# A change to a kernel

A Trainium2 kernel in raw Bass. Each change is traced through the code before it is run; then its result is given, and at the end why.

## The inputs

From the reference program:

~~~python
kernel_name = 'mk_gnn_ffn_d1_gnn_r8_e90bd3'
~~~

The reference program's inputs, by name, type and shape:

~~~text
x: float32 [1250, 512]
src: int32 [20000]
dst: int32 [20000]
L0_gnn_W_self: float32 [512, 512]
L0_gnn_b_self: float32 [512]
L0_gnn_W_neigh: float32 [512, 512]
L0_gnn_b_neigh: float32 [512]
L0_gnn_ln_gamma: float32 [512]
L0_gnn_ln_beta: float32 [512]
L0_ffn_router_w: float32 [64, 512]
L0_ffn_w1: float32 [256, 512]
L0_ffn_b1: float32 [256]
L0_ffn_w2: float32 [512, 256]
L0_ffn_b2: float32 [512]
~~~

## The kernel

This version passes the check below.

~~~python
import numpy as np
import concourse.bass as bass
from concourse import mybir
from contextlib import ExitStack
N_NODES, N_EDGES, DIM, FFN, EXPERTS, CAPACITY = 1250, 20000, 512, 256, 64, 512
LN_EPS = 1e-5
ROWS = 125
TILES = N_NODES // ROWS
PAIRS = TILES // 2
KC = DIM // 128
FC = FFN // 128
GROUP = 25
GROUPS = N_NODES // GROUP
PER_TILE = ROWS // GROUP
FIFTHS = 5
FIFTH = N_NODES // FIFTHS
ALIGN = 16
WINDOW = 512
WCHUNKS = WINDOW // 128
STARTS = N_EDGES // ALIGN - WINDOW // ALIGN + 1
SAMPLES = N_EDGES // ALIGN // ROWS
ECHUNKS = -(-N_EDGES // 128)
EFULL = N_EDGES // 128
SH, SW, SG, SF = 64.0, 256.0, 64.0, 16.0
def gnn_ffn(nc, x, windows, src, dst, w_neigh_t, w_self_t, b_neigh, b_self, gamma, beta,
            router_t, w1_t, b1, w2_t, b2, out):
    f32, f16, i32, u32 = mybir.dt.float32, mybir.dt.float16, mybir.dt.int32, mybir.dt.uint32
    ALU, ACT, AX = mybir.AluOpType, mybir.ActivationFunctionType, mybir.AxisListType
    with ExitStack() as ctx:
        def sb(name, shape, dt=f32):
            return ctx.enter_context(nc.sbuf_tensor(name, shape, dt))
        def bank(name):
            return ctx.enter_context(nc.psum_tensor(name, [128, 512], f32))
        def sem(name):
            return ctx.enter_context(nc.semaphore(name))
        x_all = sb("x_all", [ROWS, TILES, DIM])
        h_all = sb("h_all", [ROWS, TILES, DIM])
        s_all = sb("s_all", [ROWS, TILES, DIM])
        g_hi = sb("g_hi", [ROWS, TILES, DIM], f16)
        g_lo = sb("g_lo", [ROWS, TILES, DIM], f16)
        adj_flat = sb("adj", [ROWS, TILES * N_NODES], f16)
        adj = adj_flat[:, :].rearrange("p (t n) -> p t n", t=TILES)
        wn_raw = sb("wn_raw", [128, KC, DIM])
        ws_raw = sb("ws_raw", [128, KC, DIM])
        w1_raw = sb("w1_raw", [128, KC, FFN])
        wr_raw = sb("wr_raw", [128, KC, EXPERTS])
        w2_raw = sb("w2_raw", [128, FC, DIM])
        wn_hi, wn_lo = sb("wn_hi", [128, KC, DIM], f16), sb("wn_lo", [128, KC, DIM], f16)
        ws_hi, ws_lo = sb("ws_hi", [128, KC, DIM], f16), sb("ws_lo", [128, KC, DIM], f16)
        w1_hi, w1_lo = sb("w1_hi", [128, KC, FFN], f16), sb("w1_lo", [128, KC, FFN], f16)
        wr_hi, wr_lo = sb("wr_hi", [128, KC, EXPERTS], f16), sb("wr_lo", [128, KC, EXPERTS], f16)
        w2_hi, w2_lo = sb("w2_hi", [128, FC, DIM], f16), sb("w2_lo", [128, FC, DIM], f16)
        bneigh = sb("bneigh", [ROWS, DIM])
        bself = sb("bself", [ROWS, DIM])
        gam = sb("gam", [ROWS, DIM])
        bet = sb("bet", [ROWS, DIM])
        b2_bc = sb("b2_bc", [ROWS, DIM])
        b1_col = sb("b1_col", [128, FC])
        ident = sb("ident", [128, 128])
        iota = sb("iota", [128, N_NODES + 1], f16)
        earlier = sb("earlier", [ROWS, ROWS], f16)
        ones = sb("ones", [ROWS, ROWS], f16)
        onesf = sb("onesf", [128, 1])
        minus_half = sb("minus_half", [ROWS, 2])
        dst_all = sb("dst_all", [ROWS, N_EDGES // ROWS], i32)
        samples = sb("samples", [ROWS, SAMPLES])
        bounds = sb("bounds", [ROWS, GROUPS])
        below_sum = sb("below_sum", [ROWS, GROUPS])
        start_f = sb("start_f", [GROUPS, 1])
        start_u = sb("start_u", [GROUPS, 1], u32)
        base_col = sb("base_col", [GROUPS, 1])
        n_valid = sb("n_valid", [GROUPS, 1])
        missed = sb("missed", [1, 1], i32)
        key_col = sb("key_col", [128, 2, WCHUNKS, GROUPS])
        hot_row_flat = sb("hot_row", [128, PER_TILE * WCHUNKS * ROWS], f16)
        hot_col_flat = sb("hot_col", [128, PER_TILE * WCHUNKS * FIFTH], f16)
        hot_row = hot_row_flat[:, :].rearrange("p (q c r) -> p q c r", q=PER_TILE, c=WCHUNKS)
        hot_col = hot_col_flat[:, :].rearrange("p (q c r) -> p q c r", q=PER_TILE, c=WCHUNKS)
        count_stage = sb("count_stage", [ROWS, PER_TILE, FIFTH], f16)
        stats = sb("stats", [ROWS, 2, 6])
        mv = sb("mv", [ROWS, 2, 2])
        rstd = sb("rstd", [ROWS, 2, 1])
        ve = sb("ve", [ROWS, 2, 1])
        hT_hi, hT_lo = sb("hT_hi", [128, 2, KC, ROWS], f16), sb("hT_lo", [128, 2, KC, ROWS], f16)
        g_f = sb("g_f", [ROWS, 2, DIM])
        stats1, mv1 = sb("stats1", [ROWS, 2, 6]), sb("mv1", [ROWS, 2, 2])
        stats2, mv2 = sb("stats2", [ROWS, 2, 6]), sb("mv2", [ROWS, 2, 2])
        ve1, rstd1 = sb("ve1", [ROWS, 2, 1]), sb("rstd1", [ROWS, 2, 1])
        ve2, rstd2 = sb("ve2", [ROWS, 2, 1]), sb("rstd2", [ROWS, 2, 1])
        deg = sb("deg", [ROWS, 2, 1])
        inv_deg = sb("inv_deg", [ROWS, 2, 1])
        relu_in = wn_raw[0:ROWS, 0:2, :]
        x1 = wn_raw[0:ROWS, 2:4, :]
        n1 = ws_raw[0:ROWS, 0:2, :]
        n1g = ws_raw[0:ROWS, 2:4, :]
        xn = g_f[:, :, :]
        xT_hi, xT_lo = sb("xT_hi", [128, KC, 2, ROWS], f16), sb("xT_lo", [128, KC, 2, ROWS], f16)
        scratch = adj_flat[0:GROUPS, :]
        def edge_words(first, rows, dt):
            part = scratch[:, 2 * WINDOW * first:2 * WINDOW * (first + rows)].bitcast(dt)
            return part.rearrange("p (a b) -> p a b", a=rows) if rows > 1 else part
        win_i = edge_words(0, 2, i32).rearrange("p a b -> p (a b)")
        win = edge_words(2, 2, f32)
        keys = edge_words(4, 2, f32)
        below = adj_flat[:, 18 * WINDOW:18 * WINDOW + 2 * GROUPS * SAMPLES].bitcast(f32).rearrange(
            "p (g s) -> p g s", g=GROUPS)
        local, valid, fifth = edge_words(6, 1, f32), edge_words(7, 1, f32), edge_words(8, 1, f32)
        hot_words = hot_row_flat[:, :]
        hid = hot_words[:, 0:4 * FC * ROWS].bitcast(f32).rearrange("p (f n) -> p f n", f=FC)
        hid_hi = hot_words[:, 4 * FC * ROWS:6 * FC * ROWS].rearrange("p (f n) -> p f n", f=FC)
        hid_lo = hot_words[:, 6 * FC * ROWS:8 * FC * ROWS].rearrange("p (f n) -> p f n", f=FC)
        logits = sb("logits", [ROWS, 2, EXPERTS])
        top = sb("top", [ROWS, 2])
        shifted = sb("shifted", [ROWS, 2, EXPERTS])
        expd = sb("expd", [ROWS, 2, EXPERTS])
        esum = sb("esum", [ROWS, 2])
        rsum = sb("rsum", [ROWS, 2])
        probs = sb("probs", [ROWS, 2, EXPERTS])
        best = sb("best", [ROWS, 2, 8])
        best_at = sb("best_at", [ROWS, 2, 8], u32)
        best_f = sb("best_f", [ROWS, 2, 8])
        first_hot = sb("first_hot", [ROWS, 2, EXPERTS], f16)
        chosen = sb("chosen", [ROWS, 2, EXPERTS], f16)
        chosen_sum = sb("chosen_sum", [ROWS, EXPERTS], f16)
        chosen_p = sb("chosen_p", [ROWS, 2, EXPERTS])
        kept_p = sb("kept_p", [ROWS, 2, EXPERTS])
        gate = sb("gate", [ROWS, 2, 1])
        gate_s = sb("gate_s", [ROWS, 2, 1])
        hot_words = hot_col_flat[0:ROWS, :]
        b2g = hot_words[:, 0:4 * DIM].bitcast(f32).rearrange("p (u n) -> p u n", u=2)
        x2b = hot_words[:, 4 * DIM:8 * DIM].bitcast(f32).rearrange("p (u n) -> p u n", u=2)
        p_T, p_G, p_S, p_A0, p_A1, p_R, p_D, p_P = [bank(n) for n in
            ("p_T", "p_G", "p_S", "p_A0", "p_A1", "p_R", "p_D", "p_P")]
        p_A = [p_A0, p_A1]
        p_N = [p_G, p_S]
        p_H, p_Y = p_A0, p_A1
        dst_in, win_in, bias_in, w1_in, wr_in, w2_in, wn_in, ws_in = [sem(n) for n in
            ("dst_in", "win_in", "bias_in", "w1_in", "wr_in", "w2_in", "wn_in", "ws_in")]
        x_in = [sem(f"x_in{t}") for t in range(TILES)]
        const_step, const_done = sem("const_step"), sem("const_done")
        below_done, start_counted, start_done = sem("below_done"), sem("start_counted"), sem("start_done")
        keys_done, keys_turned, key_cols_done = sem("keys_done"), sem("keys_turned"), sem("key_cols_done")
        missed_counted, missed_done = sem("missed_counted"), sem("missed_done")
        w_hi_done, w_lo_done = sem("w_hi_done"), sem("w_lo_done")
        dve_step, pool_step = sem("dve_step"), sem("pool_step")
        var_done, rstd_done, h_done, xb_done = sem("var_done"), sem("rstd_done"), sem("h_done"), sem("xb_done")
        hT_made, hT_hi_done, hT_lo_done = sem("hT_made"), sem("hT_hi_done"), sem("hT_lo_done")
        g_made, g_f_done, g_hi_done, g_lo_done = sem("g_made"), sem("g_f_done"), sem("g_hi_done"), sem("g_lo_done")
        s_made, s_raw_done, s_done = sem("s_made"), sem("s_raw_done"), sem("s_done")
        hot_done, counts_made, counts_staged = sem("hot_done"), sem("counts_made"), sem("counts_staged")
        counts_moved = [sem(f"counts_moved{q}") for q in range(PER_TILE)]
        neigh_made, deg_read, neigh_read = sem("neigh_made"), sem("deg_read"), sem("neigh_read")
        var1_done, rstd1_done, n1_done, x2_done = sem("var1_done"), sem("rstd1_done"), sem("n1_done"), sem("x2_done")
        var2_done, rstd2_done, xn_done = sem("var2_done"), sem("rstd2_done"), sem("xn_done")
        xT_made, xT_hi_done, xT_lo_done = sem("xT_made"), sem("xT_hi_done"), sem("xT_lo_done")
        logits_made, logits_read, shifted_done, exp_done = (sem("logits_made"), sem("logits_read"),
                                                           sem("shifted_done"), sem("exp_done"))
        chosen_done, sum_done, pos_made, gate_done = sem("chosen_done"), sem("sum_done"), sem("pos_made"), sem("gate_done")
        hid_made, gelu_done, hid_done = sem("hid_made"), sem("gelu_done"), sem("hid_done")
        y_made, x2b_done, out_done, stored = sem("y_made"), sem("x2b_done"), sem("out_done"), sem("stored")
        block = ctx.enter_context(nc.Block())
        @block.sync
        def _(sp):
            sp.dma_start(dst_all[:, :], dst.rearrange("(p k) -> p k", p=ROWS)).then_inc(dst_in, 16)
            def load_x(t):
                sp.dma_start(x_all[:, t, :], x[t * ROWS:(t + 1) * ROWS, :]).then_inc(x_in[t], 16)
            load_x(0)
            sp.dma_start(wn_raw[:, :, :], w_neigh_t.rearrange("(k p) n -> p k n", p=128)).then_inc(wn_in, 16)
            load_x(1)
            sp.dma_start(ws_raw[:, :, :], w_self_t.rearrange("(k p) n -> p k n", p=128)).then_inc(ws_in, 16)
            load_x(2)
            for row, to in ((b_neigh, bneigh), (b_self, bself), (beta, bet), (gamma, gam), (b2, b2_bc)):
                sp.dma_start(to[:, :], row.partition_broadcast(ROWS)).then_inc(bias_in, 16)
            for t in range(3, 5):
                load_x(t)
            sp.dma_start(w1_raw[:, :, :], w1_t.rearrange("(k p) n -> p k n", p=128)).then_inc(w1_in, 16)
            sp.dma_start(wr_raw[:, :, :], router_t.rearrange("(k p) n -> p k n", p=128)).then_inc(wr_in, 16)
            sp.dma_start(w2_raw[:, :, :], w2_t.rearrange("(k p) n -> p k n", p=128)).then_inc(w2_in, 16)
            sp.dma_start(b1_col[:, :], b1[:, :]).then_inc(w1_in, 16)
            for t in range(5, TILES):
                load_x(t)
            for t in range(TILES):
                for q in range(PER_TILE):
                    sp.wait_ge(counts_staged, PER_TILE * t + q + 1)
                    for f in range(FIFTHS):
                        sp.dma_start(adj[GROUP * q:GROUP * (q + 1), t, FIFTH * f:FIFTH * (f + 1)],
                                     count_stage[GROUP * f:GROUP * (f + 1), q, :]).then_inc(counts_moved[q], 16)
            for i in range(TILES):
                sp.wait_ge(out_done, i + 1)
                sp.dma_start(out[i * ROWS:(i + 1) * ROWS, :], s_all[:, i, :]).then_inc(stored, 16)
            sp.wait_ge(stored, 16 * TILES)
        @block.gpsimd
        def _(pool):
            steps = [0]
            def chain(ins):
                steps[0] += 1
                ins.then_inc(pool_step, 1)
                pool.wait_ge(pool_step, steps[0])
            pool.iota(bounds[:, :], [[GROUP, GROUPS]], base=0, channel_multiplier=0,
                      allow_small_or_imprecise_dtypes=True).then_inc(const_done, 1)
            pool.memset(minus_half[:, :], -0.5).then_inc(const_done, 1)
            pool.memset(onesf[:, :], 1.0).then_inc(const_done, 1)
            chain(pool.memset(ident[:, :], 0.0))
            pool.affine_select(out=ident[:, :], in_=ident[:, :], compare_op=ALU.not_equal, fill=1.0, base=0,
                               pattern=[[-1, 128]], channel_multiplier=1).then_inc(const_done, 1)
            pool.iota(base_col[:, :], [[0, 1]], base=0, channel_multiplier=GROUP,
                      allow_small_or_imprecise_dtypes=True).then_inc(const_done, 1)
            pool.wait_ge(const_done, 5)
            def inv_std(var_sem, rstd_sem, mean_var, v_e, r, t):
                pool.wait_ge(var_sem, t + 1)
                chain(pool.tensor_scalar(v_e[:, t % 2, :], mean_var[:, t % 2, 1:2], LN_EPS, None, ALU.add))
                pool.tensor_tensor(r[:, t % 2, :], v_e[:, t % 2, :], minus_half[:, 0:1], ALU.pow).then_inc(rstd_sem, 1)
            inv_std(var_done, rstd_done, mv, ve, rstd, 0)
            pool.iota(iota[:, :], [[1, N_NODES + 1]], base=0, channel_multiplier=0,
                      allow_small_or_imprecise_dtypes=True).then_inc(const_done, 1)
            pool.wait_ge(start_done, 1)
            pool.indirect_dma_start(win_i, None, windows[:, :],
                                    bass.IndirectOffsetOnAxis(start_u[:, 0:1], 0)).then_inc(win_in, 16)
            inv_std(var_done, rstd_done, mv, ve, rstd, 1)
            chain(pool.memset(ones[:, :], 1.0))
            pool.affine_select(out=earlier[:, :], in_=ones[:, :], compare_op=ALU.is_gt, fill=0.0, base=0,
                               pattern=[[1, ROWS]], channel_multiplier=-1).then_inc(const_done, 1)
            pool.memset(chosen_sum[:, :], 0.0).then_inc(const_done, 1)
            pool.wait_ge(bias_in, 80)
            for t in range(TILES):
                if t + 2 < TILES:
                    inv_std(var_done, rstd_done, mv, ve, rstd, t + 2)
                pool.wait_ge(h_done, t + 1)
                pool.tensor_tensor(x_all[:, t, :], x_all[:, t, :], bet[:, :], ALU.add).then_inc(xb_done, 1)
                pool.wait_ge(g_hi_done, t + 1)
                pool.tensor_tensor(g_lo[:, t, :], g_f[:, t % 2, :], g_hi[:, t, :], ALU.subtract).then_inc(g_lo_done, 1)
                pool.wait_ge(s_raw_done, t + 1)
                pool.tensor_tensor(s_all[:, t, :], s_all[:, t, :], bself[:, :], ALU.add).then_inc(s_done, 1)
            def gnn_out(i):
                pool.wait_ge(n1_done, i + 1)
                chain(pool.tensor_tensor(n1g[:, i % 2, :], n1[:, i % 2, :], gam[:, :], ALU.mult))
                pool.tensor_tensor(x_all[:, i, :], n1g[:, i % 2, :], x_all[:, i, :], ALU.add).then_inc(x2_done, 1)
            def gated_bias(i):
                pool.wait_ge(gate_done, i // 2 + 1)
                if i >= 2:
                    pool.wait_ge(out_done, i - 1)
                chain(pool.tensor_scalar(b2g[:, i % 2, :], b2_bc[:, :], gate[:, i % 2, :], None, ALU.mult))
                pool.tensor_tensor(x2b[:, i % 2, :], b2g[:, i % 2, :], x_all[:, i, :], ALU.add).then_inc(x2b_done, 1)
            for j in range(-1, PAIRS + 1):
                a = 2 * (j + 1)
                if j >= 1:
                    gated_bias(2 * j - 2)
                    gated_bias(2 * j - 1)
                if a < TILES:
                    for i in (a, a + 1):
                        inv_std(var1_done, rstd1_done, mv1, ve1, rstd1, i)
                        gnn_out(i)
                        inv_std(var2_done, rstd2_done, mv2, ve2, rstd2, i)
        @block.scalar
        def _(act):
            def split_hi(raw, hi, into):
                act.activation(hi[:], raw[:], ACT.Copy, scale=SW).then_inc(w_hi_done, 1)
            act.wait_ge(wn_in, 16)
            split_hi(wn_raw, wn_hi, 0)
            def stage_counts(g):
                t, q = divmod(g, PER_TILE)
                act.wait_ge(counts_made, g + 1)
                if t >= 1:
                    act.wait_ge(counts_moved[q], 16 * FIFTHS * t)
                act.activation(count_stage[:, q, :], p_A[g % 2][0:ROWS, 0:FIFTH], ACT.Copy).then_inc(counts_staged, 1)
            for t in range(TILES + 1):
                g0 = PER_TILE * (t - 1)
                if t < TILES:
                    act.wait_ge(hT_made, t + 1)
                    if t >= 2:
                        act.wait_ge(s_made, t - 1)
                    act.activation(hT_hi[:, t % 2, :, :], p_T[:, 0:KC * ROWS], ACT.Copy, scale=SH).then_inc(hT_hi_done, 1)
                if t == 0:
                    act.wait_ge(ws_in, 16)
                    split_hi(ws_raw, ws_hi, 1)
                if t >= 1:
                    stage_counts(g0)
                    stage_counts(g0 + 1)
                if t < TILES:
                    act.wait_ge(g_f_done, t + 1)
                    act.activation(g_hi[:, t, :], g_f[:, t % 2, :], ACT.Copy).then_inc(g_hi_done, 1)
                if t >= 1:
                    stage_counts(g0 + 2)
                    stage_counts(g0 + 3)
                if t < TILES:
                    act.wait_ge(s_made, t + 1)
                    act.activation(s_all[:, t, :], p_S[0:ROWS, :], ACT.Copy, scale=1.0 / (SH * SW)).then_inc(s_raw_done, 1)
                if t >= 1:
                    stage_counts(g0 + 4)
                if t == 2:
                    act.wait_ge(w1_in, 32)
                    split_hi(w1_raw, w1_hi, 2)
                if t == 3:
                    act.wait_ge(wr_in, 16)
                    split_hi(wr_raw, wr_hi, 3)
                if t == 4:
                    act.wait_ge(w2_in, 16)
                    split_hi(w2_raw, w2_hi, 4)
            for j in range(PAIRS):
                for i in (2 * j, 2 * j + 1):
                    act.wait_ge(xT_made, i + 1)
                    if j >= 1:
                        act.wait_ge(hid_made, j)
                    act.activation(xT_hi[:, :, i % 2, :], p_T[:, 0:KC * ROWS].rearrange("p (k n) -> p k n", k=KC),
                                   ACT.Copy, scale=SH).then_inc(xT_hi_done, 1)
                act.wait_ge(shifted_done, j + 1)
                act.activation(expd[:, :, :], shifted[:, :, :], ACT.Exp).then_inc(exp_done, 1)
                act.wait_ge(hid_made, j + 1)
                if j >= 1:
                    act.wait_ge(hid_done, j)
                for k in range(FC):
                    ins = act.activation(hid[:, k, :], p_H[:, 2 * ROWS * k:2 * ROWS * (k + 1)], ACT.Gelu,
                                         bias=b1_col[:, k:k + 1], scale=1.0 / (SH * SW))
                ins.then_inc(gelu_done, 1)
        @block.tensor
        def _(pe):
            def products(bank_ap, pairs_, n_chunks, made):
                for k in range(n_chunks):
                    for m, (a, b) in enumerate(pairs_):
                        ins = pe.matmul(bank_ap, a(k), b(k), start=(k == 0 and m == 0),
                                        stop=(k == n_chunks - 1 and m == len(pairs_) - 1))
                if made is not None:
                    ins.then_inc(made, 1)
            def turn_h(t):
                pe.wait_ge(h_done, t + 1)
                if t >= 1:
                    pe.wait_ge(hT_lo_done, t)
                for k in range(KC):
                    ins = pe.transpose(p_T[:, ROWS * k:ROWS * (k + 1)], h_all[:, t, 128 * k:128 * (k + 1)],
                                       ident[0:ROWS, 0:ROWS])
                ins.then_inc(hT_made, 1)
            def h_times(t, w_hi, w_lo, bank_, made):
                products(bank_[0:ROWS, :], [(lambda k: hT_hi[:, t % 2, k, :], lambda k: w_hi[:, k, :]),
                                            (lambda k: hT_hi[:, t % 2, k, :], lambda k: w_lo[:, k, :]),
                                            (lambda k: hT_lo[:, t % 2, k, :], lambda k: w_hi[:, k, :])], KC, made)
            def count(g):
                q = g % PER_TILE
                pe.wait_ge(hot_done, g + 1)
                if g >= 2:
                    pe.wait_ge(counts_staged, g - 1)
                for c in range(WCHUNKS):
                    ins = pe.matmul(p_A[g % 2][0:ROWS, 0:FIFTH], hot_row[:, q, c, :], hot_col[:, q, c, :],
                                    start=(c == 0), stop=(c == WCHUNKS - 1))
                ins.then_inc(counts_made, 1)
            pe.wait_ge(const_done, 5)
            pe.wait_ge(below_done, 1)
            pe.matmul(p_R[0:GROUPS, 0:1], below_sum[:, :], onesf[0:ROWS, :], start=True, stop=True).then_inc(start_counted, 1)
            for t in range(TILES + 1):
                g0 = PER_TILE * (t - 1)
                if t < TILES:
                    turn_h(t)
                if t >= 1:
                    count(g0)
                    count(g0 + 1)
                if t < TILES:
                    if t == 0:
                        pe.wait_ge(w_lo_done, 1)
                    pe.wait_ge(hT_lo_done, t + 1)
                    if t >= 1:
                        pe.wait_ge(g_f_done, t)
                    h_times(t, wn_hi, wn_lo, p_G, g_made)
                if t >= 1:
                    count(g0 + 2)
                    count(g0 + 3)
                if t < TILES:
                    if t == 0:
                        pe.wait_ge(w_lo_done, 2)
                    if t >= 1:
                        pe.wait_ge(s_raw_done, t)
                    h_times(t, ws_hi, ws_lo, p_S, s_made)
                if t >= 1:
                    count(g0 + 4)
                if t == 0:
                    pe.wait_ge(keys_done, 1)
                    for n in range(2 * WCHUNKS):
                        kind, c = divmod(n, WCHUNKS)
                        ins = pe.transpose(p_R[:, GROUPS * n:GROUPS * (n + 1)], keys[:, kind, 128 * c:128 * (c + 1)],
                                           ident[0:GROUPS, 0:GROUPS])
                    ins.then_inc(keys_turned, 1)
                    pe.matmul(p_D[0:1, 0:1], n_valid[:, :], onesf[0:GROUPS, :], start=True, stop=True).then_inc(missed_counted, 1)
            for q in range(PER_TILE):
                pe.wait_ge(counts_moved[q], 16 * FIFTHS * TILES)
            pe.wait_ge(g_lo_done, TILES)
            pe.wait_ge(w_lo_done, 5)
            pe.wait_ge(const_done, 8)
            pe.wait_ge(missed_done, 1)
            def neighbours(i):
                src_tile = slice(ROWS * i, ROWS * (i + 1))
                if i < 2:
                    pe.wait_ge(s_raw_done, TILES)
                else:
                    pe.wait_ge(neigh_read, i - 1)
                if i >= 1:
                    pe.wait_ge(deg_read, i)
                for b in range(TILES):
                    pe.matmul(p_N[i % 2][0:ROWS, :], adj[:, b, src_tile], g_hi[:, b, :], start=(b == 0), stop=False)
                    pe.matmul(p_N[i % 2][0:ROWS, :], adj[:, b, src_tile], g_lo[:, b, :], start=False, stop=(b == TILES - 1))
                    ins = pe.matmul(p_D[0:ROWS, i % 2:i % 2 + 1], adj[:, b, src_tile], ones[:, 0:1],
                                    start=(b == 0), stop=(b == TILES - 1))
                ins.then_inc(neigh_made, 1)
            def turn_xn(i):
                pe.wait_ge(xn_done, i + 1)
                if i >= 1:
                    pe.wait_ge(xT_lo_done, i)
                for k in range(KC):
                    ins = pe.transpose(p_T[:, ROWS * k:ROWS * (k + 1)], xn[:, i % 2, 128 * k:128 * (k + 1)],
                                       ident[0:ROWS, 0:ROWS])
                ins.then_inc(xT_made, 1)
            def route(j):
                pe.wait_ge(xT_lo_done, 2 * j + 2)
                if j >= 1:
                    pe.wait_ge(logits_read, j)
                for u in range(2):
                    products(p_R[0:ROWS, EXPERTS * u:EXPERTS * (u + 1)],
                             [(lambda k: xT_hi[:, k, u, :], lambda k: wr_hi[:, k, :]),
                              (lambda k: xT_hi[:, k, u, :], lambda k: wr_lo[:, k, :]),
                              (lambda k: xT_lo[:, k, u, :], lambda k: wr_hi[:, k, :])], KC,
                             logits_made if u == 1 else None)
            def hidden(j):
                if j >= 1:
                    pe.wait_ge(gelu_done, j)
                for f in range(FC):
                    cols = slice(128 * f, 128 * (f + 1))
                    products(p_H[:, 2 * ROWS * f:2 * ROWS * (f + 1)],
                             [(lambda k: w1_hi[:, k, cols], lambda k: xT_hi[:, k, :, :]),
                              (lambda k: w1_hi[:, k, cols], lambda k: xT_lo[:, k, :, :]),
                              (lambda k: w1_lo[:, k, cols], lambda k: xT_hi[:, k, :, :])], KC,
                             hid_made if f == FC - 1 else None)
            def positions(j):
                pe.wait_ge(chosen_done, j + 1)
                if j >= 1:
                    pe.wait_ge(sum_done, j)
                    pe.wait_ge(gate_done, j)
                for u in range(2):
                    to = p_P[0:ROWS, EXPERTS * u:EXPERTS * (u + 1)]
                    pe.matmul(to, ones[:, :], chosen_sum[:, :], start=True, stop=False)
                    if u == 1:
                        pe.matmul(to, ones[:, :], chosen[:, 0, :], start=False, stop=False)
                    ins = pe.matmul(to, earlier[:, :], chosen[:, u, :], start=False, stop=True)
                ins.then_inc(pos_made, 1)
            def ffn_out(i):
                u = i % 2
                pe.wait_ge(hid_done, i // 2 + 1)
                if i >= 1:
                    pe.wait_ge(out_done, i)
                tok = slice(ROWS * u, ROWS * (u + 1))
                products(p_Y[0:ROWS, :], [(lambda k: hid_hi[:, k, tok], lambda k: w2_hi[:, k, :]),
                                          (lambda k: hid_hi[:, k, tok], lambda k: w2_lo[:, k, :]),
                                          (lambda k: hid_lo[:, k, tok], lambda k: w2_hi[:, k, :])], FC, y_made)
            for j in range(-1, PAIRS + 1):
                a, b, c = 2 * (j + 1), 2 * j, 2 * (j - 1)
                if a < TILES:
                    neighbours(a)
                if c >= 0:
                    positions(j - 1)
                if 0 <= b < TILES:
                    turn_xn(b)
                if c >= 0:
                    ffn_out(c)
                if a < TILES:
                    neighbours(a + 1)
                if 0 <= b < TILES:
                    turn_xn(b + 1)
                if c >= 0:
                    ffn_out(c + 1)
                if 0 <= b < TILES:
                    route(j)
                    hidden(j)
        @block.vector
        def _(dve):
            steps = [0]
            def chain(ins):
                steps[0] += 1
                ins.then_inc(dve_step, 1)
                dve.wait_ge(dve_step, steps[0])
            def ts(o, i, s1, s2, op0, op1=None):
                return dve.tensor_scalar(o, i, s1, s2, op0) if op1 is None else dve.tensor_scalar(o, i, s1, s2, op0, op1)
            def stt(o, i0, s, i1, op0, op1):
                return dve.scalar_tensor_tensor(out=o, in0=i0, scalar=s, in1=i1, op0=op0, op1=op1)
            def statistics(src_ap, st, m, done):
                chain(dve.bn_stats(st, src_ap))
                dve.bn_aggr(m, st).then_inc(done, 1)
            def stats_x(t):
                dve.wait_ge(x_in[t], 16)
                if t >= 2:
                    dve.wait_ge(rstd_done, t - 1)
                    dve.wait_ge(h_done, t - 1)
                statistics(x_all[:, t, :], stats[:, t % 2, :], mv[:, t % 2, :], var_done)
            def norm_x(t):
                dve.wait_ge(var_done, t + 1)
                dve.wait_ge(rstd_done, t + 1)
                ts(h_all[:, t, :], x_all[:, t, :], mv[:, t % 2, 0:1], rstd[:, t % 2, :],
                   ALU.subtract, ALU.mult).then_inc(h_done, 1)
            def split_lo(raw, hi, lo, n):
                dve.wait_ge(w_hi_done, n + 1)
                stt(lo[:], raw[:], SW, hi[:], ALU.mult, ALU.subtract).then_inc(w_lo_done, 1)
            dve.wait_ge(dst_in, 16)
            dve.wait_ge(const_done, 5)
            chain(dve.tensor_copy(samples[:, :], dst_all[:, ::ALIGN]))
            chain(dve.tensor_tensor(below[:, :, :], samples[:, :].unsqueeze(1).broadcast_to([ROWS, GROUPS, SAMPLES]),
                                    bounds[:, :].unsqueeze(2).broadcast_to([ROWS, GROUPS, SAMPLES]), ALU.is_lt))
            dve.tensor_reduce(below_sum[:, :], below[:, :, :], AX.X, ALU.add).then_inc(below_done, 1)
            stats_x(0)
            dve.wait_ge(start_counted, 1)
            chain(ts(start_f[:, :], p_R[0:GROUPS, 0:1], -1.0, 0.0, ALU.add, ALU.max))
            ts(start_u[:, :], start_f[:, :], float(STARTS - 1), None, ALU.min).then_inc(start_done, 1)
            norm_x(0)
            split_lo(wn_raw, wn_hi, wn_lo, 0)
            stats_x(1)
            def edge_keys():
                g25 = base_col[:, 0:1]
                dve.wait_ge(win_in, 16)
                chain(dve.tensor_copy(win[:, :, :], win_i.rearrange("p (a b) -> p a b", a=2)))
                s_, d_ = win[:, 0, :], win[:, 1, :]
                chain(ts(local, d_, g25, None, ALU.subtract))
                chain(ts(valid, local, 0.0, None, ALU.is_ge))
                chain(stt(valid, local, float(GROUP), valid, ALU.is_lt, ALU.mult))
                chain(dve.tensor_reduce(n_valid[:, :], valid, AX.X, ALU.add))
                chain(ts(fifth, s_, float(FIFTH), None, ALU.is_ge))
                for f in range(2, FIFTHS):
                    chain(stt(fifth, s_, float(FIFTH * f), fifth, ALU.is_ge, ALU.add))
                chain(stt(keys[:, 1, :], fifth, -float(FIFTH), s_, ALU.mult, ALU.add))
                chain(stt(local, fifth, float(GROUP), local, ALU.mult, ALU.add))
                stt(keys[:, 0, :], local, 1.0, valid, ALU.add, ALU.mult).then_inc(keys_done, 1)
                dve.wait_ge(keys_turned, 1)
                dve.tensor_copy(key_col[:, :, :, :], p_R[:, 0:2 * WCHUNKS * GROUPS].rearrange(
                    "p (a c g) -> p a c g", a=2, c=WCHUNKS)).then_inc(key_cols_done, 1)
                dve.wait_ge(missed_counted, 1)
                ts(missed[:, :], p_D[0:1, 0:1], -1.0, float(N_EDGES), ALU.mult, ALU.add).then_inc(missed_done, 1)
                dve.wait_ge(key_cols_done, 1)
            def one_hots(g):
                q = g % PER_TILE
                if g >= PER_TILE:
                    dve.wait_ge(counts_made, g - PER_TILE + 1)
                for c in range(WCHUNKS):
                    ts(hot_row[:, q, c, :], iota[:, 1:1 + ROWS], key_col[:, 0, c, g:g + 1], None, ALU.is_equal)
                    ins = ts(hot_col[:, q, c, :], iota[:, 0:FIFTH], key_col[:, 1, c, g:g + 1], None, ALU.is_equal)
                ins.then_inc(hot_done, 1)
            for t in range(TILES):
                g0 = PER_TILE * t
                dve.wait_ge(hT_hi_done, t + 1)
                stt(hT_lo[:, t % 2, :, :].rearrange("p k n -> p (k n)"), p_T[:, 0:KC * ROWS], SH,
                    hT_hi[:, t % 2, :, :].rearrange("p k n -> p (k n)"), ALU.mult, ALU.subtract).then_inc(hT_lo_done, 1)
                if t == 0:
                    split_lo(ws_raw, ws_hi, ws_lo, 1)
                    dve.wait_ge(bias_in, 80)
                    chain(ts(bneigh[:, :], bneigh[:, :], SG, None, ALU.mult))
                else:
                    one_hots(g0)
                dve.wait_ge(g_made, t + 1)
                if t >= 2:
                    dve.wait_ge(g_lo_done, t - 1)
                stt(g_f[:, t % 2, :], p_G[0:ROWS, :], SG / (SH * SW), bneigh[:, :], ALU.mult, ALU.add).then_inc(g_f_done, 1)
                if t == 0:
                    norm_x(1)
                    stats_x(2)
                    edge_keys()
                    dve.wait_ge(const_done, 6)
                    one_hots(0)
                one_hots(g0 + 1)
                one_hots(g0 + 2)
                if t > 0 and t + 2 < TILES:
                    stats_x(t + 2)
                if t > 0 and t + 1 < TILES:
                    norm_x(t + 1)
                one_hots(g0 + 3)
                one_hots(g0 + 4)
                if t == 2:
                    split_lo(w1_raw, w1_hi, w1_lo, 2)
                if t == 3:
                    split_lo(wr_raw, wr_hi, wr_lo, 3)
                if t == 4:
                    split_lo(w2_raw, w2_hi, w2_lo, 4)
            dve.wait_ge(s_done, TILES)
            dve.wait_ge(const_done, 8)
            def combine(i):
                u = i % 2
                dve.wait_ge(neigh_made, i + 1)
                ts(deg[:, u, :], p_D[0:ROWS, u:u + 1], 1.0, SG, ALU.max, ALU.mult).then_inc(deg_read, 1)
                dve.wait_ge(deg_read, i + 1)
                chain(dve.reciprocal(inv_deg[:, u, :], deg[:, u, :]))
                stt(relu_in[:, u, :], p_N[u][0:ROWS, :], inv_deg[:, u, :], s_all[:, i, :], ALU.mult, ALU.add).then_inc(neigh_read, 1)
                dve.wait_ge(neigh_read, i + 1)
                chain(stt(x1[:, u, :], relu_in[:, u, :], 0.0, h_all[:, i, :], ALU.max, ALU.add))
                statistics(x1[:, u, :], stats1[:, u, :], mv1[:, u, :], var1_done)
            def norm_1(i):
                u = i % 2
                dve.wait_ge(rstd1_done, i + 1)
                if i >= 2:
                    dve.wait_ge(x2_done, i - 1)
                ts(n1[:, u, :], x1[:, u, :], mv1[:, u, 0:1], rstd1[:, u, :], ALU.subtract, ALU.mult).then_inc(n1_done, 1)
            def stats_2(i):
                dve.wait_ge(x2_done, i + 1)
                statistics(x_all[:, i, :], stats2[:, i % 2, :], mv2[:, i % 2, :], var2_done)
            def norm_2(i):
                u = i % 2
                dve.wait_ge(rstd2_done, i + 1)
                if i >= 2:
                    dve.wait_ge(xT_made, i - 1)
                ts(xn[:, u, :], x_all[:, i, :], mv2[:, u, 0:1], rstd2[:, u, :], ALU.subtract, ALU.mult).then_inc(xn_done, 1)
            def xT_low(i):
                dve.wait_ge(xT_hi_done, i + 1)
                stt(xT_lo[:, :, i % 2, :], p_T[:, 0:KC * ROWS].rearrange("p (k n) -> p k n", k=KC), SH,
                    xT_hi[:, :, i % 2, :], ALU.mult, ALU.subtract).then_inc(xT_lo_done, 1)
            def wide(ap):
                return ap.unsqueeze(2).broadcast_to([ROWS, 2, EXPERTS])
            def softmax_in(j):
                dve.wait_ge(logits_made, j + 1)
                ts(logits[:, :, :], p_R[0:ROWS, 0:2 * EXPERTS].rearrange("p (u e) -> p u e", u=2),
                   1.0 / (SH * SW), None, ALU.mult).then_inc(logits_read, 1)
                dve.wait_ge(logits_read, j + 1)
                chain(dve.tensor_reduce(top[:, :], logits[:, :, :], AX.X, ALU.max))
                dve.tensor_tensor(shifted[:, :, :], logits[:, :, :], wide(top[:, :]), ALU.subtract).then_inc(shifted_done, 1)
            def choose(j):
                dve.wait_ge(exp_done, j + 1)
                chain(dve.tensor_reduce(esum[:, :], expd[:, :, :], AX.X, ALU.add))
                chain(dve.reciprocal(rsum[:, :], esum[:, :]))
                chain(dve.tensor_tensor(probs[:, :, :], expd[:, :, :], wide(rsum[:, :]), ALU.mult))
                for u in range(2):
                    chain(dve.max(best[:, u, :], probs[:, u, :]))
                    chain(dve.max_index(best_at[:, u, :], best[:, u, :], probs[:, u, :]))
                chain(dve.tensor_copy(best_f[:, :, :], best_at[:, :, :]))
                if j >= 1:
                    dve.wait_ge(sum_done, j)
                for u in range(2):
                    chain(ts(first_hot[:, u, :], iota[0:ROWS, 0:EXPERTS], best_f[:, u, 0:1], None, ALU.is_equal))
                for u in range(2):
                    ins = stt(chosen[:, u, :], iota[0:ROWS, 0:EXPERTS], best_f[:, u, 1:2], first_hot[:, u, :],
                              ALU.is_equal, ALU.add)
                ins.then_inc(chosen_done, 1)
                dve.wait_ge(chosen_done, j + 1)
                dve.tensor_tensor(chosen_p[:, :, :], probs[:, :, :], chosen[:, :, :], ALU.mult)
            def gates(j):
                dve.wait_ge(pos_made, j + 1)
                chain(stt(kept_p[:, :, :], p_P[0:ROWS, 0:2 * EXPERTS].rearrange("p (u e) -> p u e", u=2), float(CAPACITY),
                          chosen_p[:, :, :], ALU.is_lt, ALU.mult))
                if j >= 1:
                    dve.wait_ge(x2b_done, 2 * j)
                chain(dve.tensor_reduce(gate[:, :, :], kept_p[:, :, :], AX.X, ALU.add))
                ts(gate_s[:, :, :], gate[:, :, :], 1.0 / (SF * SW), None, ALU.mult).then_inc(gate_done, 1)
                chain(dve.tensor_tensor(chosen_sum[:, :], chosen_sum[:, :], chosen[:, 0, :], ALU.add))
                dve.tensor_tensor(chosen_sum[:, :], chosen_sum[:, :], chosen[:, 1, :], ALU.add).then_inc(sum_done, 1)
            def split_hidden(j):
                dve.wait_ge(gelu_done, j + 1)
                if j >= 1:
                    dve.wait_ge(y_made, 2 * j)
                chain(ts(hid_hi[:, :, :], hid[:, :, :], SF, None, ALU.mult))
                stt(hid_lo[:, :, :], hid[:, :, :], SF, hid_hi[:, :, :], ALU.mult, ALU.subtract).then_inc(hid_done, 1)
            def result(i):
                u = i % 2
                dve.wait_ge(y_made, i + 1)
                dve.wait_ge(gate_done, i // 2 + 1)
                dve.wait_ge(x2b_done, i + 1)
                stt(s_all[:, i, :], p_Y[0:ROWS, :], gate_s[:, u, :], x2b[:, u, :], ALU.mult, ALU.add).then_inc(out_done, 1)
            for j in range(-1, PAIRS + 1):
                a, b, c = 2 * (j + 1), 2 * j, 2 * (j - 1)
                if c >= 0:
                    gates(j - 1)
                if 0 <= b < TILES:
                    xT_low(b)
                if c >= 0:
                    result(c)
                if a < TILES:
                    combine(a)
                if 0 <= b < TILES:
                    xT_low(b + 1)
                if a < TILES:
                    norm_1(a)
                if c >= 0:
                    result(c + 1)
                if a < TILES:
                    stats_2(a)
                    combine(a + 1)
                if 0 <= b < TILES:
                    softmax_in(j)
                if a < TILES:
                    norm_2(a)
                    norm_1(a + 1)
                if 0 <= b < TILES:
                    choose(j)
                if a < TILES:
                    stats_2(a + 1)
                if 0 <= b < TILES:
                    split_hidden(j)
                if a < TILES:
                    norm_2(a + 1)
def kernel(**inputs):
    import concourse.bacc as _bacc
    from concourse.bass_utils import run_bass_kernel_spmd as _run
    src = np.ascontiguousarray(inputs["src"])
    dst = np.ascontiguousarray(inputs["dst"])
    span = WINDOW // ALIGN
    windows = np.concatenate([np.reshape(e, (N_EDGES // ALIGN, ALIGN))[k:k + STARTS]
                              for e in (src, dst) for k in range(span)], axis=1)
    arrays_in = [
        ("x", inputs["x"]), ("windows", windows), ("src", src), ("dst", dst),
        ("w_neigh_t", inputs["L0_gnn_W_neigh"].T), ("w_self_t", inputs["L0_gnn_W_self"].T),
        ("b_neigh", inputs["L0_gnn_b_neigh"]), ("b_self", inputs["L0_gnn_b_self"]),
        ("gamma", inputs["L0_gnn_ln_gamma"]), ("beta", inputs["L0_gnn_ln_beta"]),
        ("router_t", inputs["L0_ffn_router_w"].T), ("w1_t", inputs["L0_ffn_w1"].T), ("b1", np.reshape(inputs["L0_ffn_b1"], (FC, 128)).T),
        ("w2_t", inputs["L0_ffn_w2"].T), ("b2", inputs["L0_ffn_b2"]),
    ]
    nc = _bacc.Bacc("TRN2", target_bir_lowering=False, num_devices=1)
    arrays, args = {}, []
    for name, a in arrays_in:
        a = np.ascontiguousarray(a)
        arrays[f"in_{name}"] = a
        args.append(nc.dram_tensor(f"in_{name}", a.shape, mybir.dt.from_np(a.dtype), kind="ExternalInput").ap())
    args.append(nc.dram_tensor("result", (N_NODES, DIM), mybir.dt.float32, kind="ExternalOutput").ap())
    gnn_ffn(nc, *args)
    r = _run(nc, [arrays], core_ids=[0])
    return r.results[0]["result"]
~~~

## The check

Each version is built for the chip and then run in the instruction-level simulator with its race detector on. The run must end, and the outputs must be finite and agree with the reference within bounds. A version can fail by a data race, a semaphore race, a deadlock, NaN or inf, wrong values, a read of memory that it has not written, or a refusal by the build. The simulator fills memory that was never written with NaN and refuses most reads of bytes that still belong to an earlier tile. The race detector takes semaphore waits and drains, with what follows from them, as order. Queue order serves between TensorE's matmuls and transposes, except in the row-tile case below; on another engine it does not order a compute instruction's write after an earlier compute instruction's read, whatever the distance. It also counts as data races, when nothing orders them, two engines on one PSUM bank and 32-partition quadrant, reads included; two matmuls from different row tiles of one tiling mode into one bank and quadrant; and two Pool instructions in which different Q7 cores both read or both write the same 16 partitions, the cores being counted from each operand's start partition. A wait on an engine's compute instruction covers its earlier compute instructions. Most reads of SBUF or PSUM bytes last written under another tensor's name are refused, padding included.

## Change 1, to the kernel above

~~~diff
--- before.py
+++ after.py
@@ -19,8 +19,8 @@
 WCHUNKS = WINDOW // 128
 STARTS = N_EDGES // ALIGN - WINDOW // ALIGN + 1
 SAMPLES = N_EDGES // ALIGN // ROWS
-ECHUNKS = -(-N_EDGES // 128)
-EFULL = N_EDGES // 128
+ECHUNKS = N_EDGES // ROWS
+SRC_PARTS = [(0, 500), (500, 500), (1000, 250)]
 SH, SW, SG, SF = 64.0, 256.0, 64.0, 16.0
 def gnn_ffn(nc, x, windows, src, dst, w_neigh_t, w_self_t, b_neigh, b_self, gamma, beta,
             router_t, w1_t, b1, w2_t, b2, out):
@@ -63,6 +63,7 @@
         onesf = sb("onesf", [128, 1])
         minus_half = sb("minus_half", [ROWS, 2])
         dst_all = sb("dst_all", [ROWS, N_EDGES // ROWS], i32)
+        src_all = sb("src_all", [ROWS, N_EDGES // ROWS], i32)
         samples = sb("samples", [ROWS, SAMPLES])
         bounds = sb("bounds", [ROWS, GROUPS])
         below_sum = sb("below_sum", [ROWS, GROUPS])
@@ -105,6 +106,16 @@
         below = adj_flat[:, 18 * WINDOW:18 * WINDOW + 2 * GROUPS * SAMPLES].bitcast(f32).rearrange(
             "p (g s) -> p g s", g=GROUPS)
         local, valid, fifth = edge_words(6, 1, f32), edge_words(7, 1, f32), edge_words(8, 1, f32)
+        wn_room = wn_raw[:, :, :].rearrange("p k n -> p (k n)")
+        ws_room = ws_raw[:, :, :].rearrange("p k n -> p (k n)")
+        all_counts = wn_room[0:ROWS, 0:N_NODES]
+        all_src_hot = wn_room[0:ROWS, N_NODES:N_NODES + N_NODES // 2].bitcast(f16)
+        all_dst_hot = wn_room[0:ROWS, 1880:1944].bitcast(f16)[:, 0:ROWS]
+        rest = ws_room[0:ROWS, 0:N_NODES // 2].bitcast(f16)
+        all_src = ws_room[0:ROWS, 640:640 + ECHUNKS]
+        all_dst = ws_room[0:ROWS, 800:800 + ECHUNKS]
+        all_deg = ws_room[0:ROWS, 960:960 + TILES]
+        all_inv_deg = ws_room[0:ROWS, 976:976 + TILES]
         hot_words = hot_row_flat[:, :]
         hid = hot_words[:, 0:4 * FC * ROWS].bitcast(f32).rearrange("p (f n) -> p f n", f=FC)
         hid_hi = hot_words[:, 4 * FC * ROWS:6 * FC * ROWS].rearrange("p (f n) -> p f n", f=FC)
@@ -134,6 +145,7 @@
         p_A = [p_A0, p_A1]
         p_N = [p_G, p_S]
         p_H, p_Y = p_A0, p_A1
+        src_in = sem("src_in")
         dst_in, win_in, bias_in, w1_in, wr_in, w2_in, wn_in, ws_in = [sem(n) for n in
             ("dst_in", "win_in", "bias_in", "w1_in", "wr_in", "w2_in", "wn_in", "ws_in")]
         x_in = [sem(f"x_in{t}") for t in range(TILES)]
@@ -158,10 +170,16 @@
         chosen_done, sum_done, pos_made, gate_done = sem("chosen_done"), sem("sum_done"), sem("pos_made"), sem("gate_done")
         hid_made, gelu_done, hid_done = sem("hid_made"), sem("gelu_done"), sem("hid_done")
         y_made, x2b_done, out_done, stored = sem("y_made"), sem("x2b_done"), sem("out_done"), sem("stored")
+        gen_ready, gen_src_hot, gen_deg_made, gen_deg_added = (sem("gen_ready"), sem("gen_src_hot"),
+                                                               sem("gen_deg_made"), sem("gen_deg_added"))
+        gen_zeroed, gen_hot, gen_made, gen_added = sem("gen_zeroed"), sem("gen_hot"), sem("gen_made"), sem("gen_added")
+        gen_adj_done, gen_rest_done, gen_moved_on = sem("gen_adj_done"), sem("gen_rest_done"), sem("gen_moved_on")
+        gen_fix_made, gen_fix_added = sem("gen_fix_made"), sem("gen_fix_added")
         block = ctx.enter_context(nc.Block())
         @block.sync
         def _(sp):
             sp.dma_start(dst_all[:, :], dst.rearrange("(p k) -> p k", p=ROWS)).then_inc(dst_in, 16)
+            sp.dma_start(src_all[:, :], src.rearrange("(p k) -> p k", p=ROWS)).then_inc(src_in, 16)
             def load_x(t):
                 sp.dma_start(x_all[:, t, :], x[t * ROWS:(t + 1) * ROWS, :]).then_inc(x_in[t], 16)
             load_x(0)
@@ -182,9 +200,8 @@
             for t in range(TILES):
                 for q in range(PER_TILE):
                     sp.wait_ge(counts_staged, PER_TILE * t + q + 1)
-                    for f in range(FIFTHS):
-                        sp.dma_start(adj[GROUP * q:GROUP * (q + 1), t, FIFTH * f:FIFTH * (f + 1)],
-                                     count_stage[GROUP * f:GROUP * (f + 1), q, :]).then_inc(counts_moved[q], 16)
+                    sp.dma_start(adj[GROUP * q:GROUP * (q + 1), t, :].rearrange("p (f n) -> p f n", f=FIFTHS),
+                                 count_stage[:, q, :]).then_inc(counts_moved[q], 16)
             for i in range(TILES):
                 sp.wait_ge(out_done, i + 1)
                 sp.dma_start(out[i * ROWS:(i + 1) * ROWS, :], s_all[:, i, :]).then_inc(stored, 16)
@@ -261,7 +278,7 @@
                 t, q = divmod(g, PER_TILE)
                 act.wait_ge(counts_made, g + 1)
                 if t >= 1:
-                    act.wait_ge(counts_moved[q], 16 * FIFTHS * t)
+                    act.wait_ge(counts_moved[q], 16 * t)
                 act.activation(count_stage[:, q, :], p_A[g % 2][0:ROWS, 0:FIFTH], ACT.Copy).then_inc(counts_staged, 1)
             for t in range(TILES + 1):
                 g0 = PER_TILE * (t - 1)
@@ -342,6 +359,28 @@
                     ins = pe.matmul(p_A[g % 2][0:ROWS, 0:FIFTH], hot_row[:, q, c, :], hot_col[:, q, c, :],
                                     start=(c == 0), stop=(c == WCHUNKS - 1))
                 ins.then_inc(counts_made, 1)
+            def general_counts():
+                with pe.Fori(0, ECHUNKS) as c:
+                    pe.wait_ge(gen_src_hot, c + 1)
+                    for i in range(TILES):
+                        ins = pe.matmul(p_R[0:ROWS, i:i + 1], all_src_hot[:, ROWS * i:ROWS * (i + 1)], ones[:, 0:1],
+                                        start=True, stop=True)
+                    ins.then_inc(gen_deg_made, 1)
+                with pe.Fori(0, TILES) as b:
+                    with pe.Fori(0, ECHUNKS) as c:
+                        pe.wait_ge(gen_hot, b * ECHUNKS + c + 1)
+                        for (at, n), to in zip(SRC_PARTS, (p_A0, p_A1, p_S)):
+                            ins = pe.matmul(to[0:ROWS, 0:n], all_dst_hot, all_src_hot[:, at:at + n], start=True, stop=True)
+                        ins.then_inc(gen_made, 1)
+                    pe.wait_ge(gen_rest_done, b + 1)
+                    for i in range(TILES):
+                        pe.wait_ge(gen_fix_added, b * TILES + i)
+                        src_tile = rest[:, ROWS * i:ROWS * (i + 1)]
+                        pe.matmul(p_G[0:ROWS, :], src_tile, g_hi[:, bass.ds(b, 1), :], start=True, stop=False)
+                        pe.matmul(p_G[0:ROWS, :], src_tile, g_lo[:, bass.ds(b, 1), :], start=False, stop=True)\
+                            .then_inc(gen_fix_made, 1)
+                pe.wait_ge(gen_adj_done, TILES)
+                pe.wait_ge(gen_fix_added, TILES * TILES)
             pe.wait_ge(const_done, 5)
             pe.wait_ge(below_done, 1)
             pe.matmul(p_R[0:GROUPS, 0:1], below_sum[:, :], onesf[0:ROWS, :], start=True, stop=True).then_inc(start_counted, 1)
@@ -379,11 +418,15 @@
                     ins.then_inc(keys_turned, 1)
                     pe.matmul(p_D[0:1, 0:1], n_valid[:, :], onesf[0:GROUPS, :], start=True, stop=True).then_inc(missed_counted, 1)
             for q in range(PER_TILE):
-                pe.wait_ge(counts_moved[q], 16 * FIFTHS * TILES)
+                pe.wait_ge(counts_moved[q], 16 * TILES)
             pe.wait_ge(g_lo_done, TILES)
             pe.wait_ge(w_lo_done, 5)
             pe.wait_ge(const_done, 8)
             pe.wait_ge(missed_done, 1)
+            pe.wait_ge(s_raw_done, TILES)
+            n_missed = pe.value_load(missed[0:1, 0:1], min_val=0, max_val=N_EDGES)
+            with pe.If(n_missed > 0):
+                general_counts()
             def neighbours(i):
                 src_tile = slice(ROWS * i, ROWS * (i + 1))
                 if i < 2:
@@ -520,13 +563,14 @@
                 for f in range(2, FIFTHS):
                     chain(stt(fifth, s_, float(FIFTH * f), fifth, ALU.is_ge, ALU.add))
                 chain(stt(keys[:, 1, :], fifth, -float(FIFTH), s_, ALU.mult, ALU.add))
-                chain(stt(local, fifth, float(GROUP), local, ALU.mult, ALU.add))
+                chain(stt(local, local, float(FIFTHS), fifth, ALU.mult, ALU.add))
                 stt(keys[:, 0, :], local, 1.0, valid, ALU.add, ALU.mult).then_inc(keys_done, 1)
                 dve.wait_ge(keys_turned, 1)
                 dve.tensor_copy(key_col[:, :, :, :], p_R[:, 0:2 * WCHUNKS * GROUPS].rearrange(
                     "p (a c g) -> p a c g", a=2, c=WCHUNKS)).then_inc(key_cols_done, 1)
                 dve.wait_ge(missed_counted, 1)
                 ts(missed[:, :], p_D[0:1, 0:1], -1.0, float(N_EDGES), ALU.mult, ALU.add).then_inc(missed_done, 1)
+                dve.wait_ge(missed_done, 1)
                 dve.wait_ge(key_cols_done, 1)
             def one_hots(g):
                 q = g % PER_TILE
@@ -573,6 +617,52 @@
                     split_lo(w2_raw, w2_hi, w2_lo, 4)
             dve.wait_ge(s_done, TILES)
             dve.wait_ge(const_done, 8)
+            def general_counts():
+                for q in range(PER_TILE):
+                    dve.wait_ge(counts_moved[q], 16 * TILES)
+                dve.wait_ge(src_in, 16)
+                dve.wait_ge(w_lo_done, 5)
+                dve.tensor_copy(all_src, src_all[:, :]).then_inc(gen_ready, 1)
+                ts(all_dst, dst_all[:, :], 1.0, None, ALU.add).then_inc(gen_ready, 1)
+                dve.memset(all_deg, 0.0).then_inc(gen_ready, 1)
+                dve.wait_ge(gen_ready, 3)
+                with dve.Fori(0, ECHUNKS) as c:
+                    ts(all_src_hot, iota[0:ROWS, 0:N_NODES], all_src[:, bass.ds(c, 1)], None, ALU.is_equal)\
+                        .then_inc(gen_src_hot, 1)
+                    dve.wait_ge(gen_deg_made, c + 1)
+                    dve.tensor_tensor(all_deg, all_deg, p_R[0:ROWS, 0:TILES], ALU.add).then_inc(gen_deg_added, 1)
+                    dve.wait_ge(gen_deg_added, c + 1)
+                ts(all_deg, all_deg, 1.0, SG, ALU.max, ALU.mult).then_inc(gen_ready, 1)
+                dve.wait_ge(gen_ready, 4)
+                dve.reciprocal(all_inv_deg, all_deg).then_inc(gen_ready, 1)
+                dve.wait_ge(gen_ready, 5)
+                with dve.Fori(0, TILES) as b:
+                    dve.memset(all_counts, 0.0).then_inc(gen_zeroed, 1)
+                    dve.wait_ge(gen_zeroed, b + 1)
+                    with dve.Fori(0, ECHUNKS) as c:
+                        ts(all_dst_hot, iota[0:ROWS, 1:1 + ROWS], all_dst[:, bass.ds(c, 1)], None, ALU.is_equal)
+                        ts(all_src_hot, iota[0:ROWS, 0:N_NODES], all_src[:, bass.ds(c, 1)], None, ALU.is_equal)\
+                            .then_inc(gen_hot, 1)
+                        dve.wait_ge(gen_made, b * ECHUNKS + c + 1)
+                        for (at, n), part in zip(SRC_PARTS, (p_A0, p_A1, p_S)):
+                            ins = dve.tensor_tensor(all_counts[:, at:at + n], all_counts[:, at:at + n],
+                                                    part[0:ROWS, 0:n], ALU.add)
+                        ins.then_inc(gen_added, 1)
+                        dve.wait_ge(gen_added, b * ECHUNKS + c + 1)
+                    dve.tensor_copy(adj[:, bass.ds(b, 1), :], all_counts.unsqueeze(1)).then_inc(gen_adj_done, 1)
+                    dve.wait_ge(gen_adj_done, b + 1)
+                    dve.tensor_tensor(rest.unsqueeze(1), all_counts.unsqueeze(1), adj[:, bass.ds(b, 1), :],
+                                      ALU.subtract).then_inc(gen_rest_done, 1)
+                    ts(all_dst, all_dst, float(ROWS), None, ALU.subtract).then_inc(gen_moved_on, 1)
+                    dve.wait_ge(gen_moved_on, b + 1)
+                    for i in range(TILES):
+                        dve.wait_ge(gen_fix_made, b * TILES + i + 1)
+                        stt(s_all[:, i, :], p_G[0:ROWS, :], all_inv_deg[:, i:i + 1], s_all[:, i, :], ALU.mult, ALU.add)\
+                            .then_inc(gen_fix_added, 1)
+                        dve.wait_ge(gen_fix_added, b * TILES + i + 1)
+            n_missed = dve.value_load(missed[0:1, 0:1], min_val=0, max_val=N_EDGES)
+            with dve.If(n_missed > 0):
+                general_counts()
             def combine(i):
                 u = i % 2
                 dve.wait_ge(neigh_made, i + 1)
~~~

### Trace

1. The hunks, in order.
- Constants: `ECHUNKS` becomes 20000 // 125 = 160. `EFULL` goes, and `SRC_PARTS` comes in.
- `src_all` [125, 160] i32 is new.
- Views of `wn_raw` are new: `all_counts`, `all_src_hot`, `all_dst_hot`. So are views of `ws_raw`: `rest`, `all_src`, `all_dst`, `all_deg`, `all_inv_deg`.
- Semaphores: `src_in` and 13 `gen_*`.
- SP: a load of `src_all`. The five moves per (t, q) become one, from `count_stage[:, q, :]`.
- ACT: the `counts_moved[q]` wait becomes 16·t.
- PE: a `general_counts` helper, the final `counts_moved` wait 16·TILES, a wait `s_raw_done` ≥ 10, a `value_load` and an `If`.
- DVE: `local` is formed as 5·local + fifth, a wait on `missed_done` is added, and there is a `general_counts` helper with `value_load` and `If`.

2. Space. Bytes per partition: x, h and s 61440; g_hi and g_lo 20480; adj 25000 (106920). Raw weights 8192+8192+4096+1024+4096 = 25600 (132520). Split weights 8192+8192+4096+1024+4096 = 25600 (158120). Five broadcast rows 10240 (168360). b1_col, ident, iota, earlier, ones, onesf and minus_half 8+512+2502+500+12 = 3534 (171894). dst_all 640, samples 40, bounds and below_sum 400, five tiny ones 20, key_col 1600 (174594). Hot buffers 15000, count_stage 2500 (192094). Statistics of x 80, hT 4000, g_f 4096 (200270). Small LN buffers 176, xT 4000 (204446). Router buffers 3944 (208390). The new `src_all` makes 209030. The limit is about 208 KiB = 212992. Padding each small tensor to 32 bytes adds about 900, giving some 209930. It fits with about 3 KB to spare.

3. Does the one-DMA move put counts where the PE reads them? The destination is `adj[GROUP * q:GROUP * (q + 1), t, :].rearrange("p (f n) -> p f n", f=FIFTHS)`, 25 × 5 × 250 = 31250 elements. The source is 125 × 250 = 31250. In element order, source partition r goes to destination row r // 5, fifth r % 5. The key is now `stt(local, local, float(FIFTHS), fifth, ALU.mult, ALU.add)`, which is 5·local + fifth. Edge local = 3, src = 600: fifth = 2, row 17, key 18, matched by iota value 18 at column 17. Move: 17 // 5 = 3, 17 % 5 = 2, column 600 − 500 = 100. That is adj row 3, column 600, as it should be. Largest: local 24, fifth 4 gives row 124.

4. Can an invalid edge leak in? `(local + 1) * valid` with valid 0 gives key 0 whatever `local` became, and `iota[:, 1:1 + ROWS]` begins at 1. The `stt` writes `local` over its own in0, element for element, and is chained before `keys[:, 0, :]` is computed.

5. Is the DMA legal? On both sides partitions come only from dim 0; the later dims (f, n) step inside a partition's row. That meets the Trainium skill's rule in its DMA page. By the same page k must divide 25 and 125, so k = 5 engines. The increment is still 16 because the sequencer supplies the other 11. The two sides have different shapes with equal element counts, [25, 5, 250] and [125, 250]. Whether the builder compares shapes is not visible in the printed lines. The element count per side is equal and descriptors are few (125 runs of 500 bytes).

6. Counting `counts_moved[q]`. One DMA per t gives 16 each. For t = 1 ACT waits 16 before rewriting slot q, for t = 9 it waits 144; PE waits 160 at the end. SP issues move t of slot q only after `counts_staged` ≥ 5t + q + 1, and that staging followed the wait for the prior move. So at most one DMA is in flight per semaphore, and no increment of another can fill the wait. All old multiples `16 * FIFTHS` have been changed: ACT once, PE once.

7. Does the move overwrite live scratch? At t = 0 the move writes `adj[..., 0, :]`, elements 0–1249, where `win_i` lay. It follows `counts_staged`, which follows `hot_done`, which DVE raises after `edge_keys` has waited on `keys_turned`. Later t, up to 12500, reach `below`, read before `below_done`. Ordered.

8. The load of `src_all` is on SP behind `dst_all`, under its own semaphore. No earlier reader or writer exists.

9. PE's new early wait, `pe.wait_ge(s_raw_done, TILES)`. ACT raises it in its first loop at t = 9 after `s_made` ≥ 10, which PE made before this point. ACT's remaining `stage_counts` depend on counts already issued by PE. No cycle; `neighbours(0)` had the same wait.

10. The register loads. DVE writes `missed` with `missed_done`, and now waits on it itself. Its `value_load` comes later, so it is ordered. PE waits `missed_done` ≥ 1 before its load. `missed` is [1, 1] i32, written whole. Nobody writes it again.

11. What value is loaded? `missed` = 20000 − p_D[0, 0], and p_D is the sum of 50 window counts, all integers exact in fp32. The kernel before the change used no fallback and gave right results, so every edge lay in its window and each was counted once: `missed` = 0, within `min_val=0, max_val=N_EDGES`. Both engines test `n_missed > 0`, false, and skip. The `If` bodies do not run, so their semaphores stay 0 and nothing later waits on any.

12. The skipped code must still build. Views: `all_counts` 0–1249, `all_src_hot` 1250–1874, `all_dst_hot` 1880–1943 of 2048 words. `rest` 0–624, `all_src` 640–799, `all_dst` 800–959, `all_deg` 960–969, `all_inv_deg` 976–985. All disjoint and in bounds. Matmul outputs are 1, 500, 500, 250 and 512 fp32 columns, each within one bank; K and M are 125, and operands are f16. `g_hi[:, bass.ds(b, 1), :]` is [125, 1, 512] against a [125, 512] output, as `hidden` already feeds a 3-D moving operand to a 2-D output. DVE's `tensor_tensor` takes at most one PSUM input each time.

13. Would the fallback even be consistent? PE waits `gen_hot` ≥ 160b + c + 1 and DVE raises it once per inner trip; `gen_made` mirrors it. The fix wait is 10b + i, beginning at 0, against one `gen_fix_added` per trip. The last value, 100, equals `TILES * TILES`. The counts pair up. Waits with loop-register expressions and a scalar operand at `bass.ds(c, 1)` depend on builder support that is not printed.

14. Semaphore total: the old list is under 110 names including `x_in` and `counts_moved`; 14 more stays below the 256 on the core, of which some are reserved.

15. Weighing. No fault is found on the executed path. The riskiest new access is the single DMA from `count_stage[:, q, :]` into the 5-way split of `adj`. It is closed by the key line with `float(FIFTHS)` and the `counts_moved[q]` waits at 16·t. The residual risk is a build refusal, from the unequal DMA shapes or a register-addressed operand in the guarded code. The forecast is that it passes.

Verdict before the run: it passes the check (chance of passing: 76 in 100).

### Result

The version failed with a semaphore race.

~~~text
SemaphoreRace: The program ends on core 0 but no engine of the core is ordered after these semaphore increments. Wait for each on core 0 before the program ends (a plain Pool drain also waits for Pool's own DMAs):
  semaphore $100 src_in: SP (I-53) (incremented it to 16)
~~~

## Trying a fix

The message names one semaphore, `src_in`, brought to 16 by an SP instruction. That is the new load `sp.dma_start(src_all[:, :], ...).then_inc(src_in, 16)`, which SP issues on every run. Its only wait, `dve.wait_ge(src_in, 16)`, stands inside DVE's `general_counts`, under `with dve.If(n_missed > 0):`. With every edge in its window, `missed` is 20000 - 20000 = 0, so the body is skipped and no engine waits for the load. SP's last wait is on `stored`, another semaphore, and does not cover it. One repair is a wait for 16 that runs on both paths. Directly before DVE's `value_load` it also still precedes the copy from `src_all`. The other semaphores waited on in the guarded bodies are either raised only there or also waited on outside.

~~~diff
--- before.py
+++ after.py
@@ -621,5 +621,4 @@
                 for q in range(PER_TILE):
                     dve.wait_ge(counts_moved[q], 16 * TILES)
-                dve.wait_ge(src_in, 16)
                 dve.wait_ge(w_lo_done, 5)
                 dve.tensor_copy(all_src, src_all[:, :]).then_inc(gen_ready, 1)
@@ -661,4 +660,5 @@
                             .then_inc(gen_fix_added, 1)
                         dve.wait_ge(gen_fix_added, b * TILES + i + 1)
+            dve.wait_ge(src_in, 16)
             n_missed = dve.value_load(missed[0:1, 0:1], min_val=0, max_val=N_EDGES)
             with dve.If(n_missed > 0):
~~~

DVE now waits for `src_in` to reach 16 whatever `n_missed` is, so the load is ordered before the end. SP issues that load second with no wait in front, so the new wait cannot deadlock; counts and space stay the same. In the fallback the wait still precedes the read of `src_all`. The remaining risk is a later check, such as the output comparison, that the message hid. The traced move and keys agree, so a pass is likely. Chance of passing: 92 in 100.

The patched version passed the check.

The run confirms that an unconditional wait closes the fault; the patched version was not run on a chip. It cures: the load now ends before the program does, on both paths. In exchange DVE may not enter `combine` until the load has landed, even where the data go unread; a wait by SP after its `stored` wait, with DVE's own wait kept in the branch, would leave DVE free where the branch is skipped. The guarded bodies were skipped, so the fallback is unproven.

## Why change 1 failed

The deciding rule comes from the message: before the program ends, some engine must be ordered after each DMA's increment, by a wait that executes or, for Pool's own DMAs, a plain Pool drain. A wait in a skipped branch orders nothing. Before the change the kernel had no `If`, and SP's other loads were waited for on every run, as `dst_in` still is by DVE.

A chip would very likely not be harmed; this was not run. `src_all` is unread on the path taken. The Trainium skill's DMA page says that a semaphore increment lands only after every earlier write from the same SDMA engine, across queues. By its rule for k, a [125, ...] transfer uses the lowest 5 engines if the instruction carries those dims. On the same condition the later output stores use the same 5, so `stored` at 160 would already imply that the load's increments landed.

The trace in hindsight. Step 8 is true as written but stopped short: "No earlier reader or writer exists." It looked for conflicts over the bytes and did not ask who waits for the load on the executed path. Step 11 then concluded that both `If` bodies are skipped and that "their semaphores stay 0". That holds for the `gen_*` names, incremented only inside, but not for a semaphore that SP raises outside and DVE awaits only inside. Joining steps 8 and 11 gives the failure, and the printed code shows all of it.

Step 11's inference that `missed` is 0 agrees with the message: had DVE taken the branch, its wait would have ordered the increment. Step 15 placed the residual risk only in a build refusal.

To carry over. For every DMA's semaphore increment that runs on a path, check that on that same path some engine is ordered after it before the program ends. A wait inside an `If` counts only where the branch is taken, so an unconditional DMA for data used only there needs such an order on the path that skips the branch too.
